# A change to a kernel

A Trainium2 kernel in raw Bass. Each change is traced through the code before it is run; then its result is given, and at the end why.

## The inputs

From the reference program:

~~~python
kernel_name = 'mk_seq_preln_d2_jaxref_r4_9aa738'
~~~

The reference program's inputs, by name, type and shape:

~~~text
L0_attn_x: float32 [4, 512, 512]
L0_attn_W_qkv: float32 [1536, 512]
L0_attn_W_o: float32 [512, 512]
L0_ffn_w1: float32 [1365, 512]
L0_ffn_w3: float32 [1365, 512]
L0_ffn_w2: float32 [512, 1365]
L1_attn_W_xproj: float32 [160, 512]
L1_attn_W_dt: float32 [512, 128]
L1_attn_b_dt: float32 [512]
L1_attn_A_log: float32 [512, 16]
L1_attn_D_param: float32 [512]
L1_ffn_ln1_w: float32 [512]
L1_ffn_ln2_w: float32 [512]
L1_ffn_kv_d_w: float32 [512, 128]
L1_ffn_q_d_w: float32 [512, 128]
L1_ffn_k_u_w: float32 [128, 256]
L1_ffn_v_u_w: float32 [128, 512]
L1_ffn_q_u_w: float32 [128, 256]
L1_ffn_rope_k_w: float32 [512, 256]
L1_ffn_rope_q_w: float32 [128, 256]
L1_ffn_o_w: float32 [512, 512]
L1_ffn_sh_gate: float32 [512, 256]
L1_ffn_sh_up: float32 [512, 256]
L1_ffn_sh_down: float32 [256, 512]
L1_ffn_r_gate: float32 [7, 512, 256]
L1_ffn_r_up: float32 [7, 512, 256]
L1_ffn_r_down: float32 [7, 256, 512]
L1_ffn_router_w: float32 [512, 7]
L1_ffn_router_b: float32 [7]
~~~

## The kernel

This version passes the check below. Parts that the changes do not touch are left out, as marked.

~~~python
from contextlib import ExitStack
import numpy as np
import concourse.bass as bass
from concourse import mybir
F32 = mybir.dt.float32
F32R = mybir.dt.float32r
BF16 = mybir.dt.bfloat16
U32 = mybir.dt.uint32
ALU = mybir.AluOpType
ACT = mybir.ActivationFunctionType
AX = mybir.AxisListType
P = 128
B, T, C = 4, 512, 512
NT = T // P
NK = C // P
# ... lines 16 to 19 left out
HID = int(2 * C * 4 / 3)
NM = -(-HID // P)
# ... lines 22 to 25 left out
EI = 256
ESIZE = 2 * NK * EI + 2 * C
TSIZE = 2 * NK * P + C
QKV = 3 * C
# ... lines 30 to 33 left out
PACK = {}
_at = 0
for _name, _n in (("wo", NK * C), ("wx", NK * RANK), ("wbc", NK * 96), ("wdt", C), ("wkvd", NK * P),
                  ("wqd", NK * P), ("wq", C), ("wk", C // 2), ("wv", C), ("wkr", NK * C // 2),
                  ("wo1", NK * C), ("wr", NK * 8), ("ident", P), ("bdt", NK), ("dpar", NK),
# ... lines 39 to 42 left out
NPACK = _at
NLATE = PACK["ident"][0]
NPACKB = 2 * NS * P + 3 * P
# ... lines 46 to 69 left out
T_INDEX = {key: n for n, (key, _) in enumerate(T_USES)}
T_ENGINE = dict(T_USES)
T_COUNT = {key: sum(e == eng for _, e in T_USES[:n + 1]) for n, (key, eng) in enumerate(T_USES)}
T_BANK, T_BEFORE, _held = {}, {}, {}
for _n, (_key, _) in enumerate(T_USES):
# ... lines 75 to 78 left out
def build(nc, x_in, pack_in, packb_in, wqkv_in, tern_in, exp_in, tern_q, out):
    KB = 1024
    base = 16512
    offs = {}
    def region(name, size):
        nonlocal base
        offs[name] = base
        base += size
    def at(name, shape, dtype, reg, off=0):
        return nc.alloc_sbuf_tensor_at(name, shape, dtype, offset=offs[reg] + off)
    region("pack", -(-NPACK * 4 // 32) * 32)
    region("packb", -(-NPACKB * 2 // 32) * 32)
    region("ring", 3 * ESIZE * 4)
    region("tern", 3 * TSIZE * 4)
# ... lines 93 to 98 stand in the diff
    packb = at("packb", [P, NPACKB], BF16, "packb")
    ring = at("ring", [P, 3, ESIZE], F32, "ring")
    tern = at("tern", [P, 3, TSIZE], F32R, "tern")
    X = at("X", [P, NT, C], F32, "keep")
    ACC = at("ACC", [P, NT, C], F32, "keep", 8 * KB)
    XET = at("XET", [P, NK, T], F32, "keep", 16 * KB)
    XN = at("XN", [P, 2, C], F32, "keep", 24 * KB)
    V1 = at("V1", [P, NT, NH, 33], F32, "v1")
    so = [0]
    def small(name, shape, dtype=F32):
        t = at(name, shape, dtype, "small", so[0])
        so[0] += -(-int(np.prod(shape[1:])) * 4 // 32) * 32
        assert so[0] <= 4 * KB
        return t
    ST6 = small("ST6", [P, NT, 6])
    MV = small("MV", [P, NT, 2])
# ... lines 115 to 121 left out
    SPART = small("SPART", [P, 3, NM])
    SABS = small("SABS", [P, 3])
    THR = small("THR", [P, 8])
    PR = small("PR", [P, NT, 8])
    V8 = small("V8", [P, NT, 8])
    I8 = small("I8", [P, NT, 8], U32)
    IF8 = small("IF8", [P, NT, 8])
    RT = small("RT", [P, NT, 8])
# ... lines 130 to 136 stand in the diff
    STK = at("STK", [P, 4, 2 * GH, 4, HD], F32R, "arena", 40 * KB)
    PT = at("PT", [P, 2, 1280], F32, "arena", 48 * KB)
    AO = (at("AOA", [P, NT, C], F32, "arena", 58 * KB), at("AOD", [P, NT, C], F32, "tern"))
    AOT = at("AOT", [P, NK, T], F32, "arena", 16 * KB)
    M1 = at("M1", [P, 32, HD], F32, "arena", 48 * KB)
    M2 = at("M2", [P, 32, HD], F32, "arena", 52 * KB)
    SQ = at("SQ", [P, 32, HD], F32, "arena", 56 * KB)
    KVD = at("KVD", [P, T], F32, "tern", 8 * KB)
    QD = at("QD", [P, T], F32, "tern", 10 * KB)
    PD = at("PD", [P, 3, T], F32, "arena", 48 * KB)
    PTD = at("PTD", [P, 3, T], F32, "arena", 54 * KB)
    XNH = at("XNH", [P, NK, T], F32R, "arena")
    XNL = at("XNL", [P, NK, T], F32R, "arena", 8 * KB)
    BTH = at("BTH", [P, 2, T], F32, "arena", 16 * KB)
    BG1 = at("BG1", [P, 2, T], F32, "arena", 20 * KB)
    BG = at("BG", [P, 2, T], F32, "arena", 24 * KB)
    BGH = at("BGH", [P, 2, T], F32R, "arena", 28 * KB)
    BGL = at("BGL", [P, 2, T], F32R, "arena", 32 * KB)
    DL = at("DL", [P, NK, T], F32, "arena")
    U = at("U", [P, NK, T], F32, "arena", 8 * KB)
    DA = at("DA", [P, 2, 2, T], F32, "arena", 24 * KB)
    HS = at("HS", [P, 2, 2, T], F32, "arena", 32 * KB)
    Y = at("Y", [P, NK, T], F32, "arena", 40 * KB)
    DR = at("DR", [P, T], F32, "arena", 48 * KB)
    HC = at("HC", [P, 2, 2, T], F32, "tern")
    R1 = at("R1", [96, T], F32, "tern", 8 * KB)
    BCS = at("BCS", [96, T], BF16, "tern", 10 * KB)
    BROW = at("BROW", [P, 2, T], F32, "tern", 12 * KB)
# ... lines 165 to 173 stand in the diff
        return pack[:, a:b]
    wo = cst("wo").rearrange("p (k n) -> p k n", k=NK)
    wo1 = cst("wo1").rearrange("p (k n) -> p k n", k=NK)
    wx = cst("wx").rearrange("p (k n) -> p k n", k=NK)
    wbc = cst("wbc").rearrange("p (k n) -> p k n", k=NK)
    wdt = cst("wdt")
    wkvd = cst("wkvd").rearrange("p (k n) -> p k n", k=NK)
# ... lines 181 to 189 left out
    sel = packb[0:96, 0:2 * NS * P].rearrange("p (r n) -> p r n", n=P)
    identb = packb[:, 2 * NS * P:2 * NS * P + P]
    mask_t = packb[:, 2 * NS * P + P:2 * NS * P + 2 * P]
    mask_q = packb[:, 2 * NS * P + 2 * P:2 * NS * P + 3 * P]
    wqkv = ring[:, 0:2, :].rearrange("p s n -> p (s n)").rearrange("p (k n) -> p k n", k=NK)
# ... lines 195 to 197 left out
    A_UNIT = [(0, 0, 512), (1, 512, 512), (2, 1024, 256)]
    with ExitStack() as ctx:
        ps = ctx.enter_context(nc.psum_tensor("ps", [P, 8, 512], F32))
        sems = []
        def sem(name):
            s = ctx.enter_context(nc.semaphore(name))
            sems.append(s.num)
            return s
        x_loaded = sem("x_loaded")
        const_loaded = sem("const_loaded")
        wqkv_loaded = sem("wqkv_loaded")
        tern_loaded = [sem(f"tern_loaded{j}") for j in range(3)]
# ... lines 210 to 224 stand in the diff
        n_stats = sem("n_stats")
        n_aggr = sem("n_aggr")
        n_rstd = sem("n_rstd")
        n_xn = sem("n_xn")
        n_hi = sem("n_hi")
        y_base = sem("y_base")
        pool_step = sem("pool_step")
# ... lines 232 to 249 left out
        a_pv = sem("a_pv")
        recip_done = sem("recip_done")
        a_head = sem("a_head")
# ... lines 253 to 265 left out
        b_down = sem("b_down")
# ... lines 267 to 300 left out
        HIGH = (slice(0, 2), slice(0, 4, 2))
        LOW = (slice(2, 4), slice(1, 4, 2))
# ... lines 303 to 306 left out
        def tile(i):
            return slice(i * P, (i + 1) * P)
# ... lines 309 to 312 left out
        def t_emptied(eng, key):
            eng.wait_ge(t_free[T_ENGINE[key]], T_COUNT[key])
# ... lines 315 to 328 left out
        def pe_project(pe, s, w):
            for i in range(NT):
                pe.wait_ge(a_head if s == 0 else d_head, NH)
# ... lines 332 to 345 left out
        def pe_A_qkv(pe, i, part):
            for k in range(NK):
                last = pe.matmul(ps[:, 2 + 3 * (i % 2) + part], XNT[:, k, tile(i)],
                                 wqkv[:, k, part * C:(part + 1) * C], start=(k == 0), stop=(k == NK - 1))
            return last
        def pe_A(pe, experts):
# ... lines 352 to 372 left out
                pe_A_qkv(pe, i, 2).then_inc(v_done, 1)
                if i == 2:
                    for j in range(NT - 1):
                        pe_stack(pe, 0, 0, j)
            pe_stack(pe, 0, 0, NT - 1)
            for h in range(NH):
# ... lines 379 to 384 stand in the diff
                for n, (unit, col, width) in enumerate(A_UNIT):
                    u = 3 * h + n
                    if u >= 4:
                        pe.wait_ge(a_exp, u - 3)
                    for kt in (k for k in range(NT) if A_PLACE[k][0] == unit):
                        off = A_PLACE[kt][1] - col
                        w = T - kt * P
                        pe.matmul(ps[:, 2 + u % 4, off:off + w], QKS[:, g % 2, GH + hh, tile(kt)],
                                  QKS[:, g % 2, hh, kt * P:T], start=True, stop=False, skip_group_check=True)
                        last = pe.matmul(ps[:, 2 + u % 4, off:off + P], identb, mask_t, start=False, stop=True,
                                         skip_group_check=True)
                    last.then_inc(a_scores, 1)
# ... lines 397 to 402 stand in the diff
            if not experts:
                pe.wait_ge(late_loaded, 16)
            pe_project(pe, 0, wo)
        def pe_A_pv(pe, h):
            if h == 0:
                pe.wait_ge(v_copied, NT)
            pe.wait_ge(a_exp, 3 * (h + 1))
            if h >= 2:
                pe.wait_ge(a_head, h - 1)
# ... lines 412 to 416 left out
            last.then_inc(a_pv, 1)
# ... lines 418 to 421 left out
        def pe_B(pe, experts):
            if experts:
                pe_E_up(pe, 1, 0)
            for i in range(2, NT):
                pe_norm(pe, 1, i)
            if experts:
                pe_E_up(pe, 1, 1)
                for i in range(NT):
# ... lines 430 to 436 stand in the diff
                    if m >= 2:
                        pe.wait_ge(b_g if n else b_g1, m - 1)
                    for k in range(NK):
                        for a in range(2):
                            w = (n * NK + k) * P
                            last = pe.matmul(ps[:, h_bank(m) + n], tern[:, m % 3, w:w + P], parts[a][:, k],
                                             start=(k + a == 0), stop=(k == NK - 1 and a == 1))
                    last.then_inc(b_h3 if n else b_h1, 1)
            def down(m):
# ... lines 446 to 449 left out
                for i in range(NT):
                    for a in range(2):
                        last = pe.matmul(ps[:, 4 + i], (BGH, BGL)[a][:, m % 2, tile(i)],
                                         tern[:, m % 3, 2 * NK * P:TSIZE],
                                         start=(m + a == 0), stop=(m == NM - 1 and a == 1),
                                         skip_group_check=True)
                last.then_inc(b_down, 1)
            up(0)
            for m in range(1, NM):
                up(m)
                down(m - 1)
            down(NM - 1)
        def z_bank(j):
            return (0, 1, 6, 7)[j]
        def pe_C_prep(pe, experts):
            if experts:
                pe.wait_ge(b_g, NM)
# ... lines 467 to 502 left out
        def pe_C_sum(pe, u):
            n, q = divmod(u, 2)
            pe.wait_ge(c_hc, u + 1)
            for j in range(2):
                last = pe.matmul(ps[:, 2 + 2 * q + j], ident, HC[:, u % 2, j], start=(n == 0), stop=(n == NS - 1),
                                 skip_group_check=True)
# ... lines 509 to 528 left out
        def pe_D(pe, experts):
            t_emptied(pe, ("norm", 3, NT - 1))
            for n, w in enumerate((wkvd, wqd)):
# ... lines 532 to 537 left out
            for i in range(NT):
# ... lines 539 to 544 left out
                pe.matmul(ps[:, b0 + 1, 0:C // 2], KVD[:, tile(i)], wk, start=True, stop=True)
                for k in range(NK):
                    last = pe.matmul(ps[:, b0 + 1, C // 2:C], XNT[:, k, tile(i)], wkr[:, k],
# ... lines 548 to 555 left out
            for u in range(NU + 4):
                if u < NU:
# ... lines 558 to 565 left out
                    pe.matmul(ps[:, bank, 0:(i + 1) * P], QKS[:, g % 2, hh, tile(i)],
                              QKS[:, g % 2, GH + hh, 0:(i + 1) * P], start=True, stop=False, skip_group_check=True)
                    pe.matmul(ps[:, bank, tile(i)], identb, mask_q, start=False, stop=True,
                              skip_group_check=True).then_inc(d_scores, 1)
# ... lines 570 to 591 left out
        def copy_p(eng, copy, v):
            key = ("p", v)
            eng.wait_ge(t_full, T_INDEX[key] + 1)
            if v >= 3:
                eng.wait_ge(d_pv, v - 2)
# ... lines 597 to 606 left out
        def pe_E_gate_up(pe, e, m, n):
# ... lines 608 to 612 left out
            for k in range(NK):
                c = (n * NK + k) * EI + m * P
                last = pe.matmul(ps[:, e_banks(e)[n]], ring[:, e_slot(e), c:c + P], XET[:, k],
# ... lines 616 to 620 left out
        def pe_E_down(pe, e, i):
# ... lines 622 to 625 left out
            for m in range(2):
                c = 2 * NK * EI + m * C
                last = pe.matmul(ps[:, e_banks(e)[2 + d % 2]], GE[:, e % 2, m, tile(i)],
                                 ring[:, e_slot(e), c:c + C], start=(m == 0), stop=(m == 1))
# ... lines 630 to 670 left out
        def v_normalize(v, k, i):
# ... lines 672 to 676 left out
            elif k:
                v.wait_ge(t_full, T_INDEX["norm", k - 1, i + 2] + 1)
            if k == 4:
                v.tensor_scalar(XN[:, i % 2], ACC[:, i], RS[:, i, 1:2], None, ALU.mult).then_inc(n_xn, 1)
                v.wait_ge(n_xn, 4 * k + i + 1)
                v.tensor_tensor(ACC[:, i], ACC[:, i], X[:, i], ALU.add).then_inc(y_base, 1)
                return
            r = RS[:, i, 3:4] if k == 3 else RS[:, i, 1:2]
            v.tensor_scalar(XN[:, i % 2], X[:, i], MV[:, i, 0:1], r, ALU.subtract, ALU.mult).then_inc(n_xn, 1)
        def v_evac_scaled(v, k, i, dst, w):
            v.wait_ge(t_full, T_INDEX["norm", k, i] + 1)
            v.tensor_tensor(dst[:, :, tile(i)],
                            ps[:, T_BANK["norm", k, i]].rearrange("p (j t) -> p j t", j=NK),
                            w.rearrange("p (j t) -> p j t", t=1).to_broadcast([P, NK, P]),
                            ALU.mult).then_inc(t_free["dve"], 1)
        def evac_stack(eng, copy, s, g, i):
            key = ("stack", s, g, i)
            eng.wait_ge(t_full, T_INDEX[key] + 1)
            if g >= 2:
                if s == 0:
                    eng.wait_ge(a_scores, 3 * GH * (g - 1))
                else:
                    eng.wait_ge(d_scores, NT * GH * (g - 1))
# ... lines 700 to 704 left out
        def v_head(v, s, h):
            if s == 0:
                v.wait_ge(a_pv, h + 1)
# ... lines 708 to 712 left out
            v.tensor_tensor(AO[s][:, :, h * HD:(h + 1) * HD], o[:, :, 0:HD],
                            DN[:, h % 2].rearrange("p (i d) -> p i d", d=1).to_broadcast([P, NT, HD]),
                            ALU.mult).then_inc(a_head if s == 0 else d_head, 1)
        def v_A(v, experts):
# ... lines 717 to 721 left out
            for i in range(NT + 1):
                if i < NT:
                    v_stats(v, 0, i, X[:, i])
# ... lines 725 to 732 left out
            for i in range(NT + 1):
                if i < NT:
# ... lines 735 to 739 left out
                    v.tensor_tensor(M1[:], qk, cos_a[:, i:i + 1, :].to_broadcast([P, 32, HD]),
                                    ALU.mult).then_inc(rope_parts, 1)
                    for z in range(2):
                        v.tensor_tensor(M2[:, :, z::2], qk[:, :, 1 - z::2],
                                        sin_a[:, i:i + 1, z::2].to_broadcast([P, 32, HD // 2]),
                                        ALU.mult).then_inc(rope_parts, 1)
                    v.tensor_reduce(SS[:, i], SQ[:], AX.X, ALU.add).then_inc(ss_ready, 1)
                    v.wait_ge(rope_parts, 3 * (i + 1))
                    v.tensor_tensor(QN[:, i], M1[:], M2[:], ALU.add).then_inc(rope_done, 1)
                if i:
# ... lines 750 to 752 left out
                    v.tensor_tensor(QN[:, j], QN[:, j],
                                    RN[:, j].rearrange("p (h d) -> p h d", d=1).to_broadcast([P, 32, HD]),
                                    ALU.mult).then_inc(qn_ready, 1)
            for i in range(NT):
                v_evac_stack(v, 0, 0, i)
            for h in range(NH):
# ... lines 759 to 767 stand in the diff
                if i < NT:
                    v.wait_ge(proj_done, i + 1)
                    v.tensor_tensor(X[:, i], X[:, i], ps[:, 2 + i], ALU.add).then_inc(x_added, 1)
                    v.wait_ge(x_added, i + 1)
# ... lines 772 to 777 stand in the diff
            v.wait_ge(n_hi, i + 1)
            v.tensor_tensor(XNL[:, :, tile(i)], ps[:, T_BANK[key]].rearrange("p (j t) -> p j t", j=NK),
                            XNH[:, :, tile(i)].bitcast(F32), ALU.subtract).then_inc(t_free["dve"], 1)
        def v_B(v, experts):
            if experts:
                v_E_gate(v, 2)
# ... lines 784 to 791 left out
            for m in range(NM):
# ... lines 793 to 795 left out
                v.scalar_tensor_tensor(BG1[:, m % 2], BTH[:, m % 2], 1.0, ps[:, h_bank(m)], ALU.add,
                                       ALU.mult).then_inc(b_g1, 1)
                v.wait_ge(b_h3, m + 1)
                v.wait_ge(b_g1, m + 1)
                if m >= 2:
                    v.wait_ge(b_hi, m - 1)
                    v.wait_ge(b_lo, m - 1)
                v.tensor_tensor(BG[:, m % 2], BG1[:, m % 2], ps[:, h_bank(m) + 1], ALU.mult).then_inc(b_g, 1)
                v.wait_ge(b_hi, m + 1)
                if m >= 2:
# ... lines 806 to 811 stand in the diff
                    v.scalar_tensor_tensor(X[:, i], ps[:, 4 + i], THR[:, 7:8], X[:, i], ALU.mult,
                                           ALU.add).then_inc(x_added, 1)
                    v.wait_ge(x_added, NT + i + 1)
                    v_stats(v, 2, i, X[:, i])
                if i:
                    v_normalize(v, 2, i - 1)
                if i == 2 and experts:
# ... lines 819 to 824 stand in the diff
            v.wait_ge(c_split, 1)
            v.tensor_tensor(R1[:], rows, BCS[:], ALU.subtract).then_inc(c_split, 1)
            v.wait_ge(c_split, 2)
            for p0 in (32, 64):
                v.tensor_copy(BCS[p0:p0 + 32], R1[p0:p0 + 32]).then_inc(c_split, 1)
            v.wait_ge(c_split, 4)
            v.tensor_tensor(R1[64:96], R1[64:96], BCS[64:96], ALU.subtract).then_inc(c_split, 1)
# ... lines 832 to 836 left out
            for j in range(NK):
                v.wait_ge(c_abs, j + 1)
                v.tensor_scalar(DL[:, j], ps[:, z_bank(j)], cst("bdt")[:, j:j + 1], 0.0, ALU.add,
# ... lines 840 to 846 left out
        def C_delta(eng, q):
            j = slice(2 * q, 2 * q + 2)
            eng.tensor_tensor(DL[:, j], DL[:, j], U[:, j], ALU.add).then_inc(c_delta[q], 1)
            eng.wait_ge(c_delta[q], 1)
            eng.tensor_tensor(U[:, j], DL[:, j], XNT[:, j], ALU.mult).then_inc(c_u[q], 1)
        def row(n, c):
            return ps[:, 6 * (1 - n % 2) + c:6 * (1 - n % 2) + c + 1, :].to_broadcast([P, 2, T])
        def C_in(eng, u):
            n, q = divmod(u, 2)
            eng.wait_ge(c_rowB_out, n + 1)
            if n == 0:
                eng.wait_ge(c_u[q], 1)
            if u >= 2:
                eng.wait_ge(c_hc, u - 1)
            b = BROW[:, n % 2:n % 2 + 1, :].to_broadcast([P, 2, T]) if q else row(n, 0)
            eng.tensor_tensor(HS[:, u % 2], U[:, 2 * q:2 * q + 2], b, ALU.mult).then_inc(c_bu[q], 1)
        def v_C_scan(v, u):
# ... lines 864 to 867 left out
            v.tensor_tensor_scan(h, DA[:, u % 2].rearrange("p j t -> p (j t)"), h, 0.0, ALU.mult,
                                 ALU.add).then_inc(c_scan, 1)
        def v_C_out(v, u, experts):
# ... lines 871 to 877 left out
            v.tensor_tensor(dst, HS[:, u % 2], row(n, 1), ALU.mult).then_inc(c_hc, 1)
# ... lines 879 to 892 left out
        def v_E_gate(v, q):
# ... lines 894 to 896 left out
            v.scalar_tensor_tensor(EG1[:, q % 2], ETH[:, q % 2], 1.0, ps[:, e_banks(q // 2)[0]],
                                   ALU.add, ALU.mult).then_inc(e_g1, 1)
        def v_E_up(v, q):
# ... lines 900 to 904 left out
            v.tensor_tensor(GE[:, e % 2, m], EG1[:, q % 2], ps[:, e_banks(e)[1]], ALU.mult).then_inc(e_ge, 1)
        def v_E_acc(v, e, i):
# ... lines 907 to 911 left out
            v.scalar_tensor_tensor(ACC[:, i], ps[:, e_banks(e)[2 + d % 2]], w, ACC[:, i], ALU.mult,
                                   ALU.add).then_inc(e_acc, 1)
        def v_scan(v, experts):
            steps = v_C_steps(v, experts)
            downs = [(2, 2), (2, 3)] if experts else []
            for q in range(6, 14):
                e, m = divmod(q, 2)
                for _ in range(2):
# ... lines 920 to 944 left out
        def v_C_end(v, experts):
# ... lines 946 to 949 left out
            for j in range(NK):
                v.wait_ge(c_y, 2 * NS - (3 if experts else 1) + j // 2)
                y = Y[:, j] if experts else ps[:, 2 + j]
                v.scalar_tensor_tensor(Y[:, j], XNT[:, j], cst("dpar")[:, j:j + 1], y, ALU.mult,
                                       ALU.add).then_inc(c_yt, 1)
# ... lines 955 to 959 left out
            for i in range(NT + 1):
                if i < NT:
                    v.wait_ge(t_full, T_INDEX["y", i] + 1)
                    v.tensor_tensor(X[:, i], X[:, i], ps[:, T_BANK["y", i]], ALU.add).then_inc(t_free["dve"], 1)
                    t_emptied(v, ("y", i))
                    v_stats(v, 3, i, X[:, i])
# ... lines 966 to 975 left out
        def v_D(v, experts):
            for i in range(NT):
                b0 = 2 + 3 * (i % 2)
                v.wait_ge(p_copied, i + 1)
                r = ps[:, b0:b0 + 2, C // 2:C].rearrange("p s (h d) -> p s h d", d=RD)
# ... lines 981 to 984 left out
                for s in range(2):
                    ins = v.tensor_tensor(m1[:, s], r[:, s], cos_d[:, i, s:s + 1, :].to_broadcast([P, NH, RD]),
                                          ALU.mult)
                ins.then_inc(rope_parts, 1)
                for z in range(2):
                    a, b = z * RD // 2, (1 - z) * RD // 2
                    for s in range(2):
                        ins = v.tensor_tensor(m2[:, s, :, a:a + RD // 2], r[:, s, :, b:b + RD // 2],
                                              sin_d[:, i, s:s + 1, a:a + RD // 2].to_broadcast([P, NH, RD // 2]),
                                              ALU.mult)
                    ins.then_inc(rope_parts, 1)
                v.wait_ge(rope_parts, 3 * NT + 3 * (i + 1))
                v.tensor_tensor(QN[:, i, :, RD:HD], M1[:, :, 0:RD], M2[:, :, 0:RD],
                                ALU.add).then_inc(qn_ready, 1)
            for i in range(NT):
                v_evac_stack(v, 1, 0, i)
            for u in range(NU + 4):
                h, i = divmod(u, NT)
                if u < NU:
# ... lines 1004 to 1006 left out
                    v.tensor_reduce(NMX[:, u % 4:u % 4 + 1], ps[:, 2 + u % 3, 0:(i + 1) * P], AX.X, ALU.max,
# ... lines 1008 to 1017 left out
            for i in range(NT):
                v.tensor_scalar(ACC[:, i], X[:, i], MV[:, i, 0:1], RS[:, i, 1:2], ALU.subtract,
                                ALU.mult).then_inc(y_base, 1)
            for i in range(NT + 1):
                if i >= NT - 1:
                    v_evac_scaled(v, 4, i - (NT - 1), XET, cst("ln2"))
                if i < NT:
                    v.wait_ge(proj_done, NT + i + 1)
                    v.wait_ge(y_base, i + 1)
                    v.tensor_tensor(ACC[:, i], ACC[:, i], ps[:, 2 + i], ALU.add).then_inc(x_added, 1)
# ... lines 1028 to 1033 left out
        def v_route(v):
            step = [0]
            def link(ins):
# ... lines 1037 to 1041 left out
            v.tensor_tensor(RT[:], lg, cst("rb").rearrange("p (o e) -> p o e", o=1).to_broadcast([P, NT, 8]),
                            ALU.add).then_inc(e_zb, 1)
            v.wait_ge(e_sig, 1)
            link(v.tensor_scalar(PR[:, :, 0:NR], RT2[:, :, 0:NR], 0.5, 0.5, ALU.mult, ALU.add))
            for i in range(NT):
                ins = v.max(V8[:, i], PR[:, i])
            link(ins)
            for i in range(NT):
                ins = v.max_index(I8[:, i], V8[:, i], PR[:, i])
            link(ins)
            link(v.tensor_copy(IF8[:], I8[:]))
            link(v.tensor_tensor(RSUM[:], V8[:, :, 0], V8[:, :, 1], ALU.add))
            link(v.tensor_scalar(RSUM[:], RSUM[:], 2 * SCALING, None, ALU.mult))
            link(v.reciprocal(RSUM[:], RSUM[:]))
            iota = cst("iota").rearrange("p (o e) -> p o e", o=1).to_broadcast([P, NT, 8])
            for n, r in enumerate((RT, RT2)):
                link(v.tensor_tensor(r[:], iota, IF8[:, :, n:n + 1].to_broadcast([P, NT, 8]), ALU.is_equal))
                link(v.tensor_tensor(r[:], r[:], V8[:, :, n:n + 1].to_broadcast([P, NT, 8]), ALU.mult))
            link(v.tensor_tensor(RT[:], RT[:], RT2[:], ALU.add))
            link(v.tensor_tensor(W8[:, :, 0:NR], RT[:, :, 0:NR],
                                 RSUM[:].rearrange("p (i o) -> p i o", o=1).to_broadcast([P, NT, NR]),
                                 ALU.mult))
# ... lines 1064 to 1074 left out
        def s_A(s, experts):
# ... lines 1076 to 1096 left out
            for u in range(3 * NH):
                h = u // 3
                _, col, width = A_UNIT[u % 3]
                s.wait_ge(a_scores, u + 1)
                if h >= 2:
                    s.wait_ge(a_pv, h - 1)
# ... lines 1103 to 1118 left out
        def s_v(s, k, i):
            s.wait_ge(v_done, NT * k + i + 1)
            s.copy(V1[:, i, :, 0:HD], ps[:, 4 + 3 * (i % 2)].rearrange("p (h d) -> p h d", d=HD)).then_inc(v_copied, 1)
        def s_B(s, experts):
            for i in range(NT):
                key = ("norm", 1, i)
                s.wait_ge(t_full, T_INDEX[key] + 1)
# ... lines 1126 to 1131 stand in the diff
                    s.wait_ge(b_g1, m - 1)
                s.activation(BTH[:, m % 2], ps[:, h_bank(m)], ACT.Tanh, scale=THR[:, 6:7]).then_inc(b_tanh, 1)
                s.wait_ge(b_g, m + 1)
                if m >= 2:
                    s.wait_ge(b_down, m - 1)
                s.copy(BGH[:, m % 2], BG[:, m % 2]).then_inc(b_hi, 1)
        def s_C_prep(s, experts):
# ... lines 1139 to 1186 left out
        def s_D(s):
# ... lines 1188 to 1191 left out
            for i in range(NT):
# ... lines 1193 to 1195 left out
                for z, scale in enumerate((SCALE, 1.0)):
                    ins = s.activation(qn[:, z, :, 0:RD],
                                       ps[:, b0 + z, 0:C // 2].rearrange("p (h d) -> p h d", d=RD),
# ... lines 1199 to 1218 left out
        def pool_steps(p):
            count = [0]
            def link(ins):
# ... lines 1222 to 1224 left out
            return link
        def p_rstd(p, link, k, i):
            p.wait_ge(n_aggr, 4 * k + i + 1)
            mean, var = MV[:, i, 0:1], MV[:, i, 1:2]
# ... lines 1229 to 1234 left out
            if k == 4:
                link(p.tensor_tensor(r[0], mean, mean, ALU.mult))
                link(p.tensor_tensor(r[0], r[0], var, ALU.add))
                link(p.tensor_scalar(r[0], r[0], RMS_EPS, None, ALU.add))
                p.tensor_tensor(r[1], r[0], half, ALU.pow).then_inc(n_rstd, 1)
                return
            link(p.tensor_scalar(r[0], var, LN_EPS, None, ALU.add))
# ... lines 1242 to 1244 left out
            link(p.tensor_tensor(r[1], r[0], half, ALU.pow))
            link(p.tensor_tensor(r[2], r[1], r[1], ALU.mult))
            link(p.tensor_tensor(r[2], r[2], var, ALU.mult))
            link(p.tensor_scalar(r[2], r[2], RMS_EPS, None, ALU.add))
            link(p.tensor_tensor(r[2], r[2], half, ALU.pow))
            p.tensor_tensor(r[3], r[1], r[2], ALU.mult).then_inc(n_rstd, 1)
        def p_stack(p, s, g, i):
# ... lines 1252 to 1256 left out
                before = ("stack", 1, g - 1, i) if g else ("stack", 0, NG - 1, i)
                p.wait_ge(t_full, T_INDEX[before] + 1)
                for z in range(2):
                    st, qn = stack_parts(g, i, z)
                    p.tensor_copy(st[:, :, HIGH[z]], qn).then_inc(stack_hi, 1)
            p.wait_ge(stack_hi, 2 * (n + 1))
            for z in range(2):
# ... lines 1264 to 1270 stand in the diff
                p.wait_ge(ss_ready, i + 1)
                link(p.tensor_scalar(RN[:, i], SS[:, i], 1.0 / HD, HEAD_EPS, ALU.mult, ALU.add))
                p.tensor_tensor(RN[:, i], RN[:, i], HALF[:, 0:32], ALU.pow).then_inc(rn_ready, 1)
                if i:
                    p_stack(p, 0, 0, i - 1)
            p_stack(p, 0, 0, NT - 1)
# ... lines 1277 to 1284 stand in the diff
            p.wait_ge(t_free["act"], T_COUNT["norm", 2, NT - 1])
            C_delta(p, 1)
            C_in(p, 1)
            for u in range(2 * NS):
                n, q = divmod(u, 2)
                p.wait_ge(c_hc, u + 1)
# ... lines 1291 to 1297 left out
                if n:
                    p.tensor_tensor(y, y, HC[:, u % 2], ALU.add).then_inc(c_y, 1)
        def p_D(p, link):
            for i in range(NT):
                p_rstd(p, link, 3, i)
            for g in range(NG):
                for i in range(NT):
                    p_stack(p, 1, g, i)
            for i in range(NT):
                p_rstd(p, link, 4, i)
# ... lines 1308 to 1380 stand in the diff
        def load_tern(sp, m):
# ... lines 1382 to 1387 stand in the diff
            sp.dma_start(ring[:, e_slot(e)], exp_in[e]).then_inc(exp_loaded[e_slot(e)], 16)
        def step(x_batch, out_batch, experts):
            with nc.Block() as block:
                @block.sync
# ... lines 1392 to 1409 stand in the diff
                        sp.dma_start(out_batch, ACC[:]).then_inc(stored, 16)
                        sp.dma_start(wqkv[:], wqkv_in.rearrange("p (k n) -> p k n", k=NK)).then_inc(wqkv_loaded, 16)
                    sp.dma_start(ring[:, e_slot(0)], exp_in[0]).then_inc(next_loaded, 16)
                    sp.wait_ge(next_loaded, 16)
                    if experts:
                        sp.wait_ge(stored, 16)
                        sp.wait_ge(wqkv_loaded, 16)
                @block.tensor
                def _(pe):
                    pe_A(pe, experts)
                    pe_B(pe, experts)
                    pe_C_prep(pe, experts)
                    pe_scan(pe, experts)
                    pe_C_out(pe, experts)
                    pe_D(pe, experts)
                @block.vector
                def _(v):
                    v_A(v, experts)
                    v_B(v, experts)
                    v_C_prep(v, experts)
                    v_scan(v, experts)
                    v_C_end(v, experts)
                    v_D(v, experts)
                @block.scalar
                def _(s):
                    s_A(s, experts)
                    s_B(s, experts)
                    s_C_prep(s, experts)
                    s_scan(s, experts)
                    s_D(s)
# ... lines 1440 to 1446 stand in the diff
                    p.memset(DA[:, :, :, 0:1], 0.0).then_inc(c_zero, 1)
                    p_C(p, experts)
                    p_D(p, link)
            clear()
        def finish():
            with nc.Block() as block:
                @block.sync
                def _(sp):
                    for e in range(1, NE):
                        load_expert(sp, e)
                    sp.wait_ge(e_acc, NT * NE)
                    sp.dma_start(out_rows[B - 1], ACC[:]).then_inc(stored, 16)
                    sp.wait_ge(stored, 16)
                @block.tensor
                def _(pe):
                    pe_experts(pe)
                @block.vector
                def _(v):
                    v_experts(v)
                @block.scalar
                def _(s):
                    s_experts(s)
# ... lines 1469 to 1476 left out
def kernel(**inputs):
# ... lines 1478 to 1493 left out
    pad8 = np.zeros((C, 8), np.float32)
# ... lines 1495 to 1498 left out
    cols = {
# ... lines 1500 to 1511 left out
    pack = np.zeros((P, NPACK), np.float32)
    for name, (lo, hi) in PACK.items():
        pack[:, lo:hi] = cols[name]
    packb = np.zeros((P, NPACKB), np.float32)
    for r in range(2 * NS):
        packb[[r, 32 + r, 64 + r], r * P:(r + 1) * P] = 1.0
    t0 = 2 * NS * P
    packb[:, t0:t0 + P] = np.eye(P)
    k_, q_ = np.indices((P, P))
    packb[:, t0 + P:t0 + 2 * P] = np.where(q_ < k_, MASKED, 0.0)
    packb[:, t0 + 2 * P:t0 + 3 * P] = np.where(q_ > k_, MASKED, 0.0)
    packb = packb.astype(ml_dtypes.bfloat16)
    tern = np.zeros((NM, P, TSIZE), np.float32)
    for n, name in enumerate(("L0_ffn_w1", "L0_ffn_w3")):
        w = np.zeros((NM * P, C), np.float32)
        w[:HID] = a[name]
        tern[:, :, n * NK * P:(n + 1) * NK * P] = w.reshape(NM, P, NK, P).transpose(0, 3, 2, 1).reshape(NM, P, -1)
    w = np.zeros((NM * P, C), np.float32)
    w[:HID] = a["L0_ffn_w2"].T
    tern[:, :, 2 * NK * P:] = w.reshape(NM, P, C)
    experts = np.zeros((NE, P, ESIZE), np.float32)
# ... lines 1533 to 1535 left out
        experts[e] = np.concatenate([channel_blocks(g), channel_blocks(u), channel_blocks(d)], 1)
    arrays = {
        "x": np.ascontiguousarray(a["L0_attn_x"].reshape(B * T, C)), "pack": pack, "packb": packb,
        "wqkv": np.ascontiguousarray(channel_blocks(a["L0_attn_W_qkv"].T)), "tern": tern, "experts": experts,
# ... lines 1540 to 1543 left out
    tern_q = nc.dram_tensor("tern_q", (NM, P, TSIZE), F32, kind="Internal").ap()
    out = nc.dram_tensor("out_dram", (B * T, C), F32, kind="ExternalOutput").ap()
    build(nc, *aps, tern_q, out)
    r = run_bass_kernel_spmd(nc, [{k + "_dram": v for k, v in arrays.items()}], core_ids=[0])
    return r.results[0]["out_dram"].reshape(B, T, C)
~~~

## The check

Each version is built for the chip and then run in the instruction-level simulator with its race detector on. The run must end, and the outputs must be finite and agree with the reference within bounds. A version can fail by a data race, a semaphore race, a deadlock, NaN or inf, wrong values, a read of memory that it has not written, or a refusal by the build. The simulator fills memory that was never written with NaN and refuses most reads of bytes that still belong to an earlier tile.

## Change 1, to the kernel above

~~~diff
--- before.py
+++ after.py
@@ -93,6 +93,7 @@
     region("keep", 3 * 8 * KB + 4 * KB)
     region("v1", NT * NH * 33 * 4)
     region("small", 4 * KB)
+    region("ones", P * 4)
     region("arena", 0)
     assert base % 32 == 0
     pack = at("pack", [P, NPACK], F32, "pack")
@@ -130,7 +131,7 @@
     RT2 = small("RT2", [P, NT, 8])
     RSUM = small("RSUM", [P, NT])
     W8 = small("W8", [P, NT, 8])
-    ONES = at("ONES", [P, P], F32, "keep", 24 * KB)
+    ONES = at("ONES", [P, P], F32, "ones")
     XNT = at("XNT", [P, NK, T], F32, "arena", 16 * KB)
     QN = at("QN", [P, NT, 32, HD], F32, "arena")
     QKS = at("QKS", [P, 2, 2 * GH, T], F32R, "arena", 24 * KB)
@@ -165,9 +166,8 @@
     GE = at("GE", [P, 2, 2, T], F32, "arena", 50 * KB)
     ETH = at("ETH", [P, 2, T], F32, "arena", 58 * KB)
     EG1 = at("EG1", [P, 2, T], F32, "arena", 62 * KB)
-    WT = at("WT", [P, NM, TSIZE], F32, "arena")
-    WQ = at("WQ", [P, NM, TSIZE], F32R, "arena")
-    TG = at("TG", [P, 3, TSIZE], F32, "ring", 2 * ESIZE * 4)
+    RAW = at("RAW", [P, 3, TSIZE], F32, "ring", 2 * ESIZE * 4)
+    LT = at("LT", [P, 2, TSIZE], F32, "keep", 8 * KB)
     assert offs["arena"] + 66 * KB <= 229344, offs["arena"]
     def cst(name):
         a, b = PACK[name]
@@ -210,15 +210,14 @@
         exp_loaded = [sem(f"exp_loaded{j}") for j in range(3)]
         next_loaded = sem("next_loaded")
         stored = sem("stored")
-        quant_stored = sem("quant_stored")
+        quant_stored = [sem(f"quant_stored{j}") for j in range(3)]
         late_loaded = sem("late_loaded")
-        init_done = sem("init_done")
-        chunk_loaded = [sem(f"chunk_loaded{m}") for m in range(NM)]
+        masks_loaded = sem("masks_loaded")
+        raw_loaded = [sem(f"raw_loaded{j}") for j in range(3)]
         abs_parts = sem("abs_parts")
         abs_sums = sem("abs_sums")
-        abs_total = sem("abs_total")
         thr_ready = sem("thr_ready")
-        quant_lt = [sem("quant_lt_pool"), sem("quant_lt_dve")]
+        quant_lt = sem("quant_lt")
         quant_ready = sem("quant_ready")
         an_exp = sem("an_exp")
         x_added = sem("x_added")
@@ -379,6 +378,8 @@
                 g, hh = divmod(h, GH)
                 t_emptied(pe, ("stack", 0, g, NT - 1))
                 if h == 0:
+                    if not experts:
+                        pe.wait_ge(masks_loaded, 16)
                     pe.wait_ge(v_copied, NT - 1)
                     pe.wait_ge(rope_parts, 3 * NT)
                     pe.wait_ge(qk_squared, NT)
@@ -397,6 +398,11 @@
                 for j in range(2):
                     if stack_of(h, j):
                         pe_stack(pe, 0, *stack_of(h, j))
+                if h == NM + 2 and not experts:
+                    pe.wait_ge(a_head, h - 2)
+                    pe.wait_ge(abs_sums, 1)
+                    pe.matmul(ps[:, 6 + (h - 1) % 2, 256:259], ONES[:], SABS[:], start=True, stop=True,
+                              skip_group_check=True)
                 if h:
                     pe_A_pv(pe, h - 1)
             pe_A_pv(pe, NH - 1)
@@ -430,7 +436,10 @@
                     pe_E_down(pe, 1, i)
             parts = (XNH, XNL)
             def up(m):
-                pe.wait_ge(tern_loaded[m % 3], 16 * (m // 3 + 1))
+                if experts:
+                    pe.wait_ge(tern_loaded[m % 3], 16 * (m // 3 + 1))
+                else:
+                    pe.wait_ge(quant_ready, 3 * (m + 1))
                 if m == 0:
                     t_emptied(pe, ("norm", 1, NT - 1))
                 for n in range(2):
@@ -759,9 +768,20 @@
                 for j in range(2):
                     if stack_of(h, j):
                         v_evac_stack(v, 0, *stack_of(h, j))
+                if h == NM + 2 and not experts:
+                    v_thresholds(v, h - 1)
                 if h:
                     v_head(v, 0, h - 1)
+                if not experts:
+                    if 1 <= h <= NM:
+                        v_abs_sums(v, h - 1)
+                    if h == NM + 1:
+                        v.wait_ge(abs_parts, 3 * NM)
+                        v.tensor_reduce(SABS[:], SPART[:], AX.X, ALU.add).then_inc(abs_sums, 1)
             v_head(v, 0, NH - 1)
+            if not experts:
+                v_quantise(v, 0)
+                v_quantise(v, 1)
             for i in range(NT + 1):
                 if i >= NT - 1:
                     v_evac_low(v, i - (NT - 1))
@@ -772,6 +792,45 @@
                     v_stats(v, 1, i, X[:, i])
                 if i:
                     v_normalize(v, 1, i - 1)
+        cols = (slice(0, NK * P), slice(NK * P, 2 * NK * P), slice(2 * NK * P, TSIZE))
+        def raw_chunk(eng, c):
+            eng.wait_ge(raw_loaded[c % 3], 16 * (c // 3 + 1))
+            return RAW[:, c % 3]
+        def v_abs_sums(v, m):
+            raw = raw_chunk(v, m)
+            for n, c in enumerate(cols):
+                v.tensor_reduce(SPART[:, n, m:m + 1], raw[:, c], AX.X, ALU.add,
+                                apply_absolute_value=True).then_inc(abs_parts, 1)
+        def v_thresholds(v, h):
+            v.wait_ge(a_pv, h + 1)
+            v.tensor_scalar(THR[:, 0:3], ps[:, 6 + h % 2, 256:259], 1.0 / (HID * C), 0.5, ALU.mult,
+                            ALU.mult).then_inc(thr_ready, 1)
+            v.wait_ge(thr_ready, 1)
+            v.tensor_scalar(THR[:, 3:6], THR[:, 0:3], -1.0, None, ALU.mult).then_inc(thr_ready, 1)
+            v.tensor_copy(THR[:, 6:7], THR[:, 0:1]).then_inc(thr_ready, 1)
+            v.scalar_tensor_tensor(THR[:, 7:8], THR[:, 0:1], 4.0, THR[:, 1:2], ALU.mult,
+                                   ALU.mult).then_inc(thr_ready, 1)
+            v.wait_ge(thr_ready, 4)
+            v.tensor_tensor(THR[:, 7:8], THR[:, 7:8], THR[:, 2:3], ALU.mult).then_inc(thr_ready, 1)
+            v.wait_ge(thr_ready, 5)
+        def p_below(p, m):
+            if m == 0:
+                p.wait_ge(thr_ready, 5)
+            if m >= 2:
+                p.wait_ge(quant_ready, 3 * (m - 1))
+            raw = raw_chunk(p, NM + m)
+            for n, c in enumerate(cols):
+                p.tensor_scalar(LT[:, m % 2, c], raw[:, c], THR[:, 3 + n:4 + n], None,
+                                ALU.is_lt).then_inc(quant_lt, 1)
+        def v_quantise(v, m):
+            v.wait_ge(quant_lt, 3 * (m + 1))
+            if m >= 3:
+                v.wait_ge(b_down, m - 2)
+                v.wait_ge(quant_stored[m % 3], 16 * (m // 3))
+            raw = raw_chunk(v, NM + m)
+            for n, c in enumerate(cols):
+                v.scalar_tensor_tensor(tern[:, m % 3, c], raw[:, c], THR[:, n:n + 1], LT[:, m % 2, c],
+                                       ALU.is_gt, ALU.subtract).then_inc(quant_ready, 1)
         def v_evac_low(v, i):
             key = ("norm", 1, i)
             v.wait_ge(t_full, T_INDEX[key] + 1)
@@ -806,6 +865,8 @@
                     v.wait_ge(b_down, m - 1)
                 v.tensor_tensor(BGL[:, m % 2], BG[:, m % 2], BGH[:, m % 2].bitcast(F32),
                                 ALU.subtract).then_inc(b_lo, 1)
+                if not experts and m + 2 < NM:
+                    v_quantise(v, m + 2)
             v.wait_ge(b_down, NM)
             for i in range(NT + 1):
                 if i < NT:
@@ -819,6 +880,9 @@
                     v_E_gate(v, 4)
                     v_E_up(v, 4)
         def v_C_prep(v, experts):
+            if not experts:
+                for j in range(3):
+                    v.wait_ge(quant_stored[j], 16 * ((NM - 1 - j) // 3 + 1))
             v.wait_ge(c_bc, 1)
             rows = ps[0:96, 7]
             v.tensor_copy(BCS[:], rows).then_inc(c_split, 1)
@@ -1126,6 +1190,8 @@
                 s.copy(XNH[:, :, tile(i)], ps[:, T_BANK[key]].rearrange("p (j t) -> p j t", j=NK)).then_inc(n_hi, 1)
                 if experts and i % 2:
                     s_tanh(s, 2 + i // 2)
+            if not experts:
+                s.wait_ge(thr_ready, 5)
             for m in range(NM):
                 s.wait_ge(b_h1, m + 1)
                 if m >= 2:
@@ -1264,7 +1330,7 @@
                 st, qn = stack_parts(g, i, z)
                 p.tensor_tensor(st[:, :, LOW[z]], qn, st[:, :, HIGH[z]].bitcast(F32),
                                 ALU.subtract).then_inc(stack_ready, 1)
-        def p_A(p, link):
+        def p_A(p, link, experts):
             for i in range(NT):
                 p_rstd(p, link, 0, i)
             for i in range(NT):
@@ -1277,8 +1343,14 @@
             for g in range(1, NG):
                 for i in range(NT):
                     p_stack(p, 0, g, i)
+            if not experts:
+                for m in range(2):
+                    p_below(p, m)
             for i in range(NT):
                 p_rstd(p, link, 1, i)
+            if not experts:
+                for m in range(2, NM):
+                    p_below(p, m)
         def p_C(p, experts):
             p.wait_ge(c_ln, 1)
             p.wait_ge(c_relu, NK)
@@ -1308,73 +1380,25 @@
         def clear():
             nc.all_engine_barrier(sems_to_clear=range(min(sems), max(sems) + 1))
         def prologue():
-            cols = (slice(0, NK * P), slice(NK * P, 2 * NK * P), slice(2 * NK * P, TSIZE))
             with nc.Block() as block:
                 @block.sync
                 def _(sp):
-                    for m in range(NM):
-                        sp.dma_start(WT[:, m], tern_in[m]).then_inc(chunk_loaded[m], 16)
                     sp.dma_start(pack[:, NLATE:], pack_in[:, NLATE:]).then_inc(const_loaded, 16)
-                    sp.dma_start(packb[:], packb_in).then_inc(wqkv_loaded, 16)
                     sp.dma_start(wqkv[:], wqkv_in.rearrange("p (k n) -> p k n", k=NK)).then_inc(wqkv_loaded, 16)
-                    for m in range(NM):
-                        sp.wait_ge(quant_ready, 3 * (m + 1))
-                        sp.dma_start(tern_q[m], WQ[:, m].bitcast(F32)).then_inc(quant_stored, 16)
-                    sp.wait_ge(quant_stored, 16 * NM)
-                    sp.wait_ge(wqkv_loaded, 32)
-                def below(eng, m):
-                    if m >= 3:
-                        eng.wait_ge(quant_ready, 3 * (m - 2))
-                    for n, c in enumerate(cols):
-                        eng.tensor_scalar(TG[:, m % 3, c], WT[:, m, c], THR[:, 3 + n:4 + n], None,
-                                          ALU.is_lt).then_inc(quant_lt[m % 2], 1)
+                    sp.wait_ge(wqkv_loaded, 16)
                 @block.gpsimd
                 def _(p):
                     p.memset(HALF[:], -0.5)
                     p.memset(V1[:, :, :, HD:HD + 1], 1.0)
                     p.memset(PR[:, :, NR:8], -1.0)
                     p.memset(W8[:, :, NR:8], 1.0 / (2 * SCALING))
-                    p.wait_ge(thr_ready, 2)
-                    for m in range(0, NM, 2):
-                        below(p, m)
                 @block.scalar
                 def _(s):
                     s.wait_ge(const_loaded, 16)
                     s.activation(AN[:], cst("alog"), ACT.Exp).then_inc(an_exp, 1)
-                @block.tensor
-                def _(pe):
-                    pe.wait_ge(abs_sums, 1)
-                    pe.wait_ge(init_done, 1)
-                    pe.matmul(ps[:, 2, 0:3], ONES[:], SABS[:], start=True, stop=True).then_inc(abs_total, 1)
                 @block.vector
                 def _(v):
-                    v.memset(ONES[:], 1.0).then_inc(init_done, 1)
-                    for m in range(NM):
-                        v.wait_ge(chunk_loaded[m], 16)
-                        for n, c in enumerate(cols):
-                            v.tensor_reduce(SPART[:, n, m:m + 1], WT[:, m, c], AX.X, ALU.add,
-                                            apply_absolute_value=True).then_inc(abs_parts, 1)
-                    v.wait_ge(abs_parts, 3 * NM)
-                    v.tensor_reduce(SABS[:], SPART[:], AX.X, ALU.add).then_inc(abs_sums, 1)
-                    v.wait_ge(abs_total, 1)
-                    mean = 1.0 / (HID * C)
-                    v.tensor_scalar(THR[:, 0:3], ps[:, 2, 0:3], mean, 0.5, ALU.mult, ALU.mult).then_inc(thr_ready, 1)
-                    v.wait_ge(thr_ready, 1)
-                    v.tensor_scalar(THR[:, 3:6], THR[:, 0:3], -1.0, None, ALU.mult).then_inc(thr_ready, 1)
-                    v.tensor_copy(THR[:, 6:7], THR[:, 0:1]).then_inc(thr_ready, 1)
-                    v.scalar_tensor_tensor(THR[:, 7:8], THR[:, 0:1], 4.0, THR[:, 1:2], ALU.mult,
-                                           ALU.mult).then_inc(thr_ready, 1)
-                    v.wait_ge(thr_ready, 4)
-                    v.tensor_tensor(THR[:, 7:8], THR[:, 7:8], THR[:, 2:3], ALU.mult).then_inc(thr_ready, 1)
-                    below(v, 1)
-                    for m in range(NM):
-                        v.wait_ge(quant_lt[m % 2], 3 * (m // 2 + 1))
-                        for n, c in enumerate(cols):
-                            v.scalar_tensor_tensor(WQ[:, m, c], WT[:, m, c], THR[:, n:n + 1],
-                                                   TG[:, m % 3, c], ALU.is_gt,
-                                                   ALU.subtract).then_inc(quant_ready, 1)
-                        if m % 2 == 0 and m + 3 < NM:
-                            below(v, m + 3)
+                    v.memset(ONES[:], 1.0)
                     v.wait_ge(an_exp, 1)
                     v.tensor_scalar(AN[:], AN[:], -1.0, None, ALU.mult)
             clear()
@@ -1382,6 +1406,24 @@
             if m >= 3:
                 sp.wait_ge(b_down, m - 2)
             sp.dma_start(tern[:, m % 3].bitcast(F32), tern_q[m]).then_inc(tern_loaded[m % 3], 16)
+        def quantise_chunks(sp):
+            for c in range(2 * NM):
+                if 3 <= c < NM + 3:
+                    sp.wait_ge(abs_parts, 3 * (c - 2))
+                elif c >= NM + 3:
+                    sp.wait_ge(quant_ready, 3 * (c - NM - 2))
+                sp.dma_start(RAW[:, c % 3], tern_in[c % NM]).then_inc(raw_loaded[c % 3], 16)
+                if c == 2:
+                    sp.dma_start(pack[:, :NLATE], pack_in[:, :NLATE]).then_inc(late_loaded, 16)
+                if c >= NM + 3:
+                    store_chunk(sp, c - NM - 3)
+            for m in range(NM - 3, NM):
+                sp.wait_ge(quant_ready, 3 * (m + 1))
+                store_chunk(sp, m)
+            for j in range(3):
+                sp.wait_ge(quant_stored[j], 16 * ((NM - 1 - j) // 3 + 1))
+        def store_chunk(sp, m):
+            sp.dma_start(tern_q[m], tern[:, m % 3].bitcast(F32)).then_inc(quant_stored[m % 3], 16)
         def load_expert(sp, e):
             if e >= 3:
                 sp.wait_ge(e_down, NT * (e - 2))
@@ -1392,18 +1434,18 @@
                 def _(sp):
                     sp.dma_start(X[:], x_batch).then_inc(x_loaded, 16)
                     if not experts:
-                        sp.dma_start(pack[:, :NLATE], pack_in[:, :NLATE]).then_inc(late_loaded, 16)
-                    for m in range(3):
-                        load_tern(sp, m)
+                        sp.dma_start(packb[:], packb_in).then_inc(masks_loaded, 16)
+                        quantise_chunks(sp)
                     if experts:
+                        for m in range(3):
+                            load_tern(sp, m)
                         sp.wait_ge(v_done, NT)
                         for e in range(1, 4):
                             load_expert(sp, e)
-                    for m in range(3, NM):
-                        load_tern(sp, m)
-                        if experts and m == 3:
-                            load_expert(sp, 4)
-                    if experts:
+                        for m in range(3, NM):
+                            load_tern(sp, m)
+                            if m == 3:
+                                load_expert(sp, 4)
                         for e in range(5, NE):
                             load_expert(sp, e)
                         sp.wait_ge(e_acc, NT * NE)
@@ -1440,7 +1482,7 @@
                 @block.gpsimd
                 def _(p):
                     link = pool_steps(p)
-                    p_A(p, link)
+                    p_A(p, link, experts)
                     for i in range(NT):
                         p_rstd(p, link, 2, i)
                     p.wait_ge(b_down, NM)
~~~

### Trace

1. The hunks in diff order:
- A region `ones` is added before `arena`, and ONES moves into it.
- WT, WQ and TG go. RAW `[P,3,TSIZE]` sits at ring + `2 * ESIZE * 4`, and LT `[P,2,TSIZE]` at keep + 8 KB.
- Semaphores: `quant_stored` and `raw_loaded` become lists of three, `quant_lt` becomes single, `masks_loaded` is new, and `init_done`, `chunk_loaded` and `abs_total` go.
- PE: a `masks_loaded` wait at h = 0, a threshold matmul at h = NM + 2 into bank 6 + (h-1)%2 columns 256:259, and `up` waits on `quant_ready` in the first batch.
- DVE: abs sums, thresholds and `v_quantise` are spread over v_A and v_B, and v_C_prep waits on the stores.
- ACT waits on `thr_ready`. Pool gains `p_below`.
- The prologue shrinks. SP gains `quantise_chunks` and `store_chunk`, and the first batch loads no tern from `tern_q`.

2. Constants. NK = 4, HID = int(1365.33) = 1365 and NM = 11. TSIZE = 2*4*128 + 512 = 1536 words = 6144 bytes. ESIZE = 2*4*256 + 1024 = 3072 words = 12288 bytes.

3. Space. `ones` adds 512 bytes in front of `arena`, and growth is small. An assert keeps arena + 66 KB in bounds. The total cannot be formed because lines defining the pack are left out.

4. ONES is written by `v.memset(ONES[:], 1.0)` in the prologue, which ends with `clear()`, an all-engine barrier. Its reader is the PE at h = 13. No later name covers the `ones` region. Closed.

5. Threshold chain. At h = 1..11 DVE runs `v_abs_sums(v, h-1)`, three increments each. At h = 12 it waits `abs_parts` 33 and raises `abs_sums`. PE at h = 13 waits `a_head` 11, already reached by DVE's `v_head` in trips up to h = 12, and `abs_sums` 1. The matmul goes to bank 6 + 12%2 = 6, columns 256:259. Its start clears the bits of bank 6, as the Trainium skill's PSUM page states. `pe_A_pv(12)` comes next on PE, so head 10's use of the bank is over and head 12's has not begun. DVE's `v_thresholds(v, 12)` waits `a_pv` 13, whose increment follows the new matmul on PE. The skill says MATMULs complete in program order, so the read is ordered. No cycle: DVE reaches h = 13 without needing a PE step beyond it.

6. LT lies at keep bytes 8192..20480, over ACC and the first 4 KB of XET. In the first batch no experts run, and the printed ACC writes are in v_D, after all quantising. `p_below(m)` for m >= 2 waits `quant_ready` 3*(m-1), which is the end of quantise m-2. The two LT slots rotate soundly.

7. RAW loads in the abs phase. c = 0,1,2 go without a wait. c = 3 waits `abs_parts` 3, which is chunk 0 summed. c = 11 waits 27, c = 13 waits 33. Each refill of a RAW slot follows its last reader. The ring's first two slots hold wqkv, so does RAW stay clear of them? It starts at 24576, just past them. Clear.

8. Where does RAW end? It starts at ring + 24576 and is 3 * 6144 = 18432 bytes long, so it ends at ring + 43008. The ring region is 3 * 12288 = 36864 bytes, and the next line is `region("tern", ...)`. RAW slots 0 and 1 fill ring slot 2, and RAW slot 2 is bytes 36864..43008, which is exactly `tern[:, 0]`. The old TG had the same extent, but it lived in the prologue, where tern held nothing. Now tern receives results while RAW is in use.

9. First trips of the quantise phase. Chunk c = NM + m uses RAW slot (11+m)%3: m = 0 slot 2, m = 1 slot 0, m = 2 slot 1, m = 3 slot 2. Quantise 0 therefore reads RAW slot 2 and writes `tern[:, 0]`, the same bytes with the same column slices. That is an elementwise operation in place, and each column range is read and written alike. By itself this is harmless.

10. Next load into slot 2 is c = 14 (m = 3). It takes the branch `sp.wait_ge(quant_ready, 3 * (c - NM - 2))`, which is 3 * 1 = 3, met as soon as quantise 0 is done. Then `sp.dma_start(RAW[:, c % 3], tern_in[c % NM])` writes chunk 3 raw into the bytes of `tern[:, 0]`, which now hold the quantised chunk 0. Who still needs those? Question: does any wait cover the readers?

11. Reader one is `store_chunk(sp, 0)`, the next statement in the same trip: `sp.dma_start(tern_q[m], tern[:, m % 3]...)`. No wait on `raw_loaded` or on anything else separates it from the load, and the load is issued first. The skill's DMA page says two DMAs through one queue are not ordered by that queue. So a DMA write and a DMA read of `tern[:, 0]` are in flight together.

12. Reader two is PE. `up(0)` waits `quant_ready` 3*(0+1) = 3, the same value SP waits for, and reads `tern[:, 0, w:w+P]`. `down(0)` reads columns 1024:1536 later. SP does not wait on `b_down` for the load. PE's reads and the DMA's write are unordered too, and nothing closes it.

13. Middle and last trips. c = 17 (m = 6) waits `quant_ready` 12, quantise 3's end, and again overwrites `tern[:, 0]` before store 3 and `up(3)`. c = 20 (m = 9) waits 21 and does the same to chunk 6. The `b_down` and `quant_stored` waits in `v_quantise` guard only the DVE write, not the raw load sharing its bytes.

14. Remaining places. Deadlock: quantise 3 waits `b_down` 1, `quant_stored[0]` 16 and raw chunk 14. SP issues the load and store after `quant_ready` 3, and PE's `down(0)` follows `up(1)`, fed by quantise 1 before v_B's loop. It advances. `quant_stored[j]` totals are 4, 4 and 3 stores for j = 0, 1, 2, and (10-j)//3 + 1 gives 4, 4, 3. `masks_loaded` covers packb for identb and mask_t; later readers follow on the same PE queue or after it. These places hold.

15. Weighing. The chain before c = 14 shows no fault. At c = 14 the load and the store of the same bytes go out back to back on SP with no wait, and PE is unordered against the load as well. This holds on every schedule. Wrong weights would follow too, but the race detector should meet the conflicting accesses first. The forecast is a data race on `tern[:, 0]`.

Verdict before the run: it fails with a data race (chance of passing: 3 in 100).

### Result

The version failed with a data race.

~~~text
RaceCondition: Single-core race (core 0)
READ(tern_52) without proper synchronization with prior op WRITE(RAW_114) that updates raw_loaded2 to 80, but this READ only waited on raw_loaded2 >= 64. Both are SDMA packets (numbered per (queue, engine) ring, over the whole run, in the order their producers registered them): prior is packets on HWDGE queue of SP (qSPDynamicHW) engines 0,1,2,3,4,5,6,7,8,9,10,11,12,13,14,15 (#19 on engine 0); current is packets on HWDGE queue of SP (qSPDynamicHW) engines 0,1,2,3,4,5,6,7,8,9,10,11,12,13,14,15 (#20 on engine 0): same ring (engine 0), but no packet from #19 up to (not including) #20 carries DMB, [cut]
Prior Instruction I-196 :  SP DMACopy wait:S[quant_ready]>=3 out=[dt.float32@RAW_114_set+3072:[[4608, 128], [1, 1536]]] in=[dt.float32@tern_dram_set+589824:[[1536, 128], [1, 1536]]] queue=qSPDynamicHW mode=Copy oob_is_err=True cce_op=AluOpType.bypass single_packet=False ant_dge_precooked=True  update:S[raw_loaded2]+=16
Current Instruction I-197 :  SP DMACopy out=[dt.float32@tern_q_set:[[1536, 128], [1, 1536]]] in=[dt.float32@tern_52_set:[[4608, 128], [1, 1536]]] queue=qSPDynamicHW mode=Copy oob_is_err=True cce_op=AluOpType.bypass single_packet=False ant_dge_precooked=True  update:S[quant_stored0]+=16
~~~

## Trying a fix

Steps 8 to 11 found it: `RAW_114` at +3072 is `tern[:, 0]`; load c = 14 takes `raw_loaded2` to 80, while store 0 inherits only quantise 0's wait for 64. RAW needs storage outside tern: two slots fill ring slot 2 exactly, with the waits recounted for two.

~~~diff
--- before.py
+++ after.py
@@ -167,5 +167,5 @@
     ETH = at("ETH", [P, 2, T], F32, "arena", 58 * KB)
     EG1 = at("EG1", [P, 2, T], F32, "arena", 62 * KB)
-    RAW = at("RAW", [P, 3, TSIZE], F32, "ring", 2 * ESIZE * 4)
+    RAW = at("RAW", [P, 2, TSIZE], F32, "ring", 2 * ESIZE * 4)
     LT = at("LT", [P, 2, TSIZE], F32, "keep", 8 * KB)
     assert offs["arena"] + 66 * KB <= 229344, offs["arena"]
@@ -214,5 +214,5 @@
         late_loaded = sem("late_loaded")
         masks_loaded = sem("masks_loaded")
-        raw_loaded = [sem(f"raw_loaded{j}") for j in range(3)]
+        raw_loaded = [sem(f"raw_loaded{j}") for j in range(2)]
         abs_parts = sem("abs_parts")
         abs_sums = sem("abs_sums")
@@ -795,6 +795,6 @@
         cols = (slice(0, NK * P), slice(NK * P, 2 * NK * P), slice(2 * NK * P, TSIZE))
         def raw_chunk(eng, c):
-            eng.wait_ge(raw_loaded[c % 3], 16 * (c // 3 + 1))
-            return RAW[:, c % 3]
+            eng.wait_ge(raw_loaded[c % 2], 16 * (c // 2 + 1))
+            return RAW[:, c % 2]
         def v_abs_sums(v, m):
             raw = raw_chunk(v, m)
@@ -1409,14 +1409,14 @@
         def quantise_chunks(sp):
             for c in range(2 * NM):
-                if 3 <= c < NM + 3:
-                    sp.wait_ge(abs_parts, 3 * (c - 2))
-                elif c >= NM + 3:
-                    sp.wait_ge(quant_ready, 3 * (c - NM - 2))
-                sp.dma_start(RAW[:, c % 3], tern_in[c % NM]).then_inc(raw_loaded[c % 3], 16)
+                if 2 <= c < NM + 2:
+                    sp.wait_ge(abs_parts, 3 * (c - 1))
+                elif c >= NM + 2:
+                    sp.wait_ge(quant_ready, 3 * (c - NM - 1))
+                sp.dma_start(RAW[:, c % 2], tern_in[c % NM]).then_inc(raw_loaded[c % 2], 16)
                 if c == 2:
                     sp.dma_start(pack[:, :NLATE], pack_in[:, :NLATE]).then_inc(late_loaded, 16)
-                if c >= NM + 3:
-                    store_chunk(sp, c - NM - 3)
-            for m in range(NM - 3, NM):
+                if c >= NM + 2:
+                    store_chunk(sp, c - NM - 2)
+            for m in range(NM - 2, NM):
                 sp.wait_ge(quant_ready, 3 * (m + 1))
                 store_chunk(sp, m)
~~~

RAW now ends at ring + 36864, where tern begins, so no raw load touches a quantised chunk. Load c waits for chunk c - 2's last reader: `abs_parts` 33 at c = 12, `quant_ready` 3 at c = 13. The loop stores chunks 0 to 8 and the tail 9 and 10, leaving the `quant_stored` totals alone. Two slots add no wait cycle, since quantise m needs only quantise m - 2 for its load. A second fault in left-out lines is the main risk. Chance of passing: 82 in 100.

The patched version passed the check.

The run confirms the cure: with two RAW slots no raw load reaches `tern`, and the recounted `abs_parts`, `quant_ready` and store waits end without a race or a deadlock (the patched version was not run on a chip). It adds order that the third slot spared: the load for chunk c waits for chunk c - 2's reader, one raw load less in advance. The change otherwise stands.

## Why change 1 failed

Within one ring a DMA's read is not ordered after an earlier DMA's write, and across engines nothing is ordered, so store 0 had no order against the load issued before it. A wait on the load's completion would quiet this message but store raw weights: the load has to come after store 0 and PE's reads of chunk 0, or go to other bytes. Before the change, TG lay over the same bytes only in the prologue, where results went to WQ and `clear()` closed the phase.

A chip would be harmed: raw weights can reach `tern_q[0]`, and PE's `up(0)`, released by the same `quant_ready` 3, can read them (not run).

The trace in hindsight. The forecast was right. Step 8 decided it with the overlap, and steps 10 and 11 named the exact pair that the message confirms.

Step 5 rested partly on left-out lines: the attention matmuls in `pe_A_pv` that fill banks 6 and 7 are not printed. Step 12's second conflict, PE against the same load, is real in the code but the message does not name it. The patched version lacks it, since RAW no longer reaches `tern`.

The pass settles, for the simulator only, the doubts over the threshold chain, the LT overlay and the store counts of 4, 4 and 3. Step 15's "Wrong weights would follow too" was not shown, since the run stopped at the race.

To carry over. When a scratch buffer placed by offset comes to be used in another phase, add its offset and size against its region's end and find which live buffers it overlaps. Then check that each refill is ordered after the readers of those buffers too, DMA stores on the same queue included: a store must be issued before the refill, and waited for unless each byte's read and rewrite share a ring, where the later write follows the earlier read.
